# A change to a kernel

A Trainium2 kernel in raw Bass for eight cores. Each change is traced through the code before it is run; then its result is given, and at the end why.

## The inputs

From the reference program:

~~~python
kernel_name = 'mk_seq_postln_d1_jaxref_1024_44a54b'
def setup_inputs(seed: int = 0):
    np.random.seed(seed)
    _w = jnp.asarray
    def _L0_attn_setup():
        import jax, jax.numpy as jnp
        import numpy as np
        import math
        B, T, D = (4, 2048, 1024)
        H = 16
        HD = D // H
        LAT = 128
        ROPE = 32
        EPS = 1e-06
        def rms_norm(x, g):
            rms = jnp.sqrt(jnp.mean(x * x, axis=-1, keepdims=True) + EPS)
            return g * (x / rms)
        key = jax.random.key(seed)
        ks = jax.random.split(key, 7)
        s = lambda fan_in: 1.0 / math.sqrt(fan_in)
        x = jax.random.normal(ks[0], (B, T, D), dtype=jnp.float32)
        Wq = jax.random.normal(ks[1], (D, D), dtype=jnp.float32) * s(D)
        Wkv = jax.random.normal(ks[2], (D, LAT), dtype=jnp.float32) * s(D)
        Wk = jax.random.normal(ks[3], (LAT, H * ROPE), dtype=jnp.float32) * s(LAT)
        Wv = jax.random.normal(ks[4], (LAT, H * (HD - ROPE)), dtype=jnp.float32) * s(LAT)
        Wo = jax.random.normal(ks[5], (D, D), dtype=jnp.float32) * s(D)
        q_g = jnp.ones((HD,), dtype=jnp.float32)
        k_g = jnp.ones((ROPE,), dtype=jnp.float32)
        return {'x': x, 'Wq': Wq, 'Wkv': Wkv, 'Wk': Wk, 'Wv': Wv, 'Wo': Wo, 'q_g': q_g, 'k_g': k_g}
    _L0_attn_in = _L0_attn_setup()
    def _L0_ffn_setup():
        import jax, jax.numpy as jnp
        import numpy as np
        HIDDEN = 1024
        INNER = 4096
        def _weight_quant(w):
            scale = 1.0 / jnp.clip(jnp.mean(jnp.abs(w)), 1e-05)
            wq = jnp.clip(jnp.round(w * scale), -1.0, 1.0) / scale
            return w + jax.lax.stop_gradient(wq - w)
        def _act_quant(x):
            scale = 127.0 / jnp.clip(jnp.max(jnp.abs(x), axis=-1, keepdims=True), 1e-05)
            xq = jnp.clip(jnp.round(x * scale), -128.0, 127.0) / scale
            return x + jax.lax.stop_gradient(xq - x)
        def _bitlinear(x, w):
            return jnp.einsum('bsi,oi->bso', _act_quant(x), _weight_quant(w))
        key = jax.random.key(seed)
        k0, k1, k2, k3 = jax.random.split(key, 4)
        x = jax.random.normal(k0, (4, 2048, HIDDEN), dtype=jnp.float32)
        w_gate = jax.random.normal(k1, (INNER, HIDDEN), dtype=jnp.float32) / np.sqrt(HIDDEN)
        w_up = jax.random.normal(k2, (INNER, HIDDEN), dtype=jnp.float32) / np.sqrt(HIDDEN)
        w_down = jax.random.normal(k3, (HIDDEN, INNER), dtype=jnp.float32) / np.sqrt(INNER)
        return {'x': x, 'w_gate': w_gate, 'w_up': w_up, 'w_down': w_down}
    _L0_ffn_in = _L0_ffn_setup()
    _d = {
        "L0_attn_x": _L0_attn_in["x"],
        "L0_attn_Wq": _L0_attn_in["Wq"],
        "L0_attn_Wkv": _L0_attn_in["Wkv"],
        "L0_attn_Wk": _L0_attn_in["Wk"],
        "L0_attn_Wv": _L0_attn_in["Wv"],
        "L0_attn_Wo": _L0_attn_in["Wo"],
        "L0_attn_q_g": _L0_attn_in["q_g"],
        "L0_attn_k_g": _L0_attn_in["k_g"],
        "L0_ffn_w_gate": _L0_ffn_in["w_gate"],
        "L0_ffn_w_up": _L0_ffn_in["w_up"],
        "L0_ffn_w_down": _L0_ffn_in["w_down"],
    }
    _x0 = _d["L0_attn_x"]
    _d["L0_attn_x"] = jax.random.normal(jax.random.fold_in(jax.random.key(seed), 1), (4, 4096, 1024), dtype=_x0.dtype)
    del _x0
    return _d
~~~

## The kernel

This version passes the check below. Parts that the changes do not touch are left out, as marked.

~~~python
import numpy as np
import concourse.bass as bass
import concourse.mybir as mybir
from contextlib import ExitStack
from concourse.bass_utils import run_bass_kernel_spmd
F32 = mybir.dt.float32
BF16 = mybir.dt.bfloat16
FP8 = mybir.dt.float8e4
I8 = mybir.dt.int8
AF = mybir.ActivationFunctionType
ALU = mybir.AluOpType
AX = mybir.AxisListType.X
MAGIC = float(np.float32(1.5 * 2 ** 23))
T = 4096
D = 1024
OWN = 2048
INNER = 4096
NPT = 3
LAG = 2
NW = 4
QW = 2
KEEP = (5, 7, 4)
RATE = 8.0
T_LOAD = (3.5, 6.0, 4.8)
EARLY = 3
QMM = ([(0, c) for c in range(4)], [(0, c) for c in range(4, 8)] + [(1, c) for c in range(8)])
W_UP = [s for io in range(8) for s in (io, 8 + io)]
W_DOWN = [16 + s for s in range(8)]
class Group:
    def __init__(self, bank, before, late):
        self.done = 0
        self.bank = bank
        self.before = before
        self.out = before + 1
        self.late = late
class Banks:
    def __init__(self, count, ids):
        self.count = count
        self.ids = list(ids)
        self.late = set()
        self.held = set()
        self.i = 0
    def take(self):
        for _ in self.ids:
            b = self.ids[self.i % len(self.ids)]
            self.i += 1
            if b not in self.held:
                self.held.add(b)
                g = Group(b, self.count[b], b in self.late)
                self.count[b] += 1
                return g
        raise RuntimeError("no bank is free")
    def give(self, g):
        self.held.discard(g.bank)
class HSet:
    def __init__(self, index):
        self.index = index
        self.read = [0, 0]
        self.down = [0, 0]
        self.stored = [0, 0]
        self.loads = [0, 0]
        self.fresh = [True, True]
        self.e_fresh = [True, True]
class Plan:
    def __init__(self):
        self.steps = []
        self.count = {b: 0 for b in range(8)}
        self.count["group"] = 0
        self.ring = Banks(self.count, (6, 7))
        self.wready = {}
        self.build()
    def add(self, kind, **of):
        self.steps.append((kind, of))
    def finish(self, g):
        self.count["group"] += 1
        g.done = self.count["group"]
    def build(self):
        add, ring, count = self.add, self.ring, self.count
# ... lines 79 to 92 left out
        stored = [0, 0, 0]
# ... lines 94 to 97 left out
        def may_hold(k, it):
            kind, a, j = it
            if k >= 9:
                return kind == "sum" and (a == 0 and j < 16 - KEEP[0] or a == 1 and j < EARLY)
            if k == 8:
                return kind == "sum" and a == 0
            if a == 1 and kind == "sum" and j < EARLY and st["proj"]:
                return False
            return a < 2 or k in (1, 3, 4, 7) or kind == "sum" and j < 16 - KEEP[2]
# ... lines 107 to 121 left out
        def item_due(lead=2.0):
            if st["item"] >= len(order):
                return False
            it = order[st["item"]]
            if it[0] == "keep":
                return st["dve"] <= st["now"] + lead
            return it in due and due[it] <= st["now"] + lead and st["dve"] <= st["now"] + lead
        def stream_half():
            if st["half"]:
                st["half"].pop()()
            elif st["item"] < len(order):
                stream_step(True)
        def stream_step(split=False):
            if st["half"]:
                st["half"].pop()()
            if st["item"] >= len(order):
                return
            if st["mean"] is not None and not st["proj"]:
                g = ring.take()
                add("mean", a=st["mean"], g=g)
                self.finish(g)
                ring.give(g)
                st["mean"] = None
            it = order[st["item"]]
            st["item"] += 1
            kind, a, b = it
            prefetch()
            k, m = slot_of[it if kind != "keep" else ("sum", a, b)]
            used[k] += 1
            eng = "ACT" if kind == "sum" and b % 2 and st["acts"] else "DVE"
            if eng == "DVE":
                st["dve"] = max(st["dve"], st["now"]) + (2.3 if kind == "sum" else 2.8)
            if kind == "sum":
                add("sum", a=a, b=b, k=k, m=m, eng=eng, abs=st["abs"])
                if eng == "ACT":
                    st["abs"] = (k, used[k])
                else:
                    st["dsum"] = (k, used[k])
                if b == 15:
                    add("wsum", a=a, abs=st["abs"], dsum=st["dsum"])
                    st["mean"] = a
            else:
                n = st["q"]
                add("qscale", a=a, k=k, m=m, n=n)
                st["q"] += 1
            if (kind != "sum" or b < 16 - KEEP[a]) and k in lend:
                slots.append(k)
            prefetch()
            if kind in ("keep", "quant"):
                def clip(use=used[k]):
                    o = n % 3
                    add("quant", k=k, n=n, o=o, stored=stored[o], use=use)
                    stored[o] += 1
                    add("qstore", a=a, b=b, n=n)
                    slab = 8 * a + b // 2
                    if slab in half:
                        self.wready[slab] = tuple(stored)
                    half.add(slab)
                if split:
                    st["half"].append(clip)
                else:
                    clip()
        half = set()
        def lend_slots(ks):
            for k in ks:
                lend.add(k)
                slots.append(k)
            prefetch()
        def withdraw(ks):
            for k in ks:
                lend.discard(k)
                if k in slots:
                    slots.remove(k)
        def take_back(ks):
            withdraw(ks)
            while any(slot_of[it][0] in ks for it in order[st["item"]:] if it in slot_of):
                stream_step()
# ... lines 199 to 203 left out
        def use(b):
            g = Group(b, count[b], False)
            count[b] += 1
            return g
        def latent(c5):
            g = use("p1")
            add("lat", c5=c5, g=g)
            self.finish(g)
            add("kvout", c5=c5, g=g, read=kv_read.get(c5 - 2, 0))
            self.kv[c5] = g
            x_read[c5] = g.done
        def square(g):
            i = n_sq[0] % 4
            n_sq[0] += 1
            add("square", g=g, i=i, read=sq_read[i])
            return i, n_sq[0]
        def query_norm(q):
            g = Group(q["g"].bank, 0, False)
            add("bdq", g=q["g"], i=q["sq"][0], ordinal=q["sq"][1])
            self.finish(g)
            sq_read[q["sq"][0]] = g.done
            add("lnexpq", g=q["g"], done=g.done, n=q["n"])
# ... lines 226 to 297 left out
        def flush():
            while post:
                post.pop(0)()
        def wo_ln1(ti):
            def project(fh):
                g = ring.take()
                add("wo", ti=ti, fh=fh, g=g)
                self.finish(g)
                ring.give(g)
                self.wo_out[2 * ti + fh] = g
            def store():
                add("store1", ti=ti)
                ln_done[0] = ti + 1
            def next_xo():
                if 0 < ti < 15:
                    add("xoload", ti=ti + 1)
# ... lines 314 to 316 left out
        def wo_step(n):
            while wo_pend and n:
                n -= 1
                w = wo_pend.pop(0)
                if w:
                    w()
        def wo_turn(left):
            if not ffn_on[0] or not in_up[0] or len(wo_pend) >= 2 * left - 4:
                wo_step(2)
        in_up = [False]
        recips = []
        def recip():
            if recips:
                add("recip", g16=recips.pop(0))
        def after_den(of):
            add("pv", **of)
            if of["sc"] == of["smax"] - 1:
                if of["gi"] == 0:
                    wo_step(1000)
                g16 = 4 * of["tc"] + of["gi"]
                add("chain", g16=g16)
                recips.append(g16)
# ... lines 339 to 393 left out
        tg_free, hq_n = [None, None], [0, 0]
        xqT_read = [0, 0]
        fetched, factored, n_u, n_q = set(), set(), [0], [0]
        blocks, normed, n_r = [0], [0], [0]
        def wslot(n):
            return more["order"][(n - more["first"]) % len(more["order"])]
        def more_w(new):
            n, old = nwl[0], more["order"]
            more["order"] = new + [wslot(n + k) for k in range(len(old))]
            more["first"] = n
        def ahead():
            return len(more["order"])
        def load_w(upto):
            while nwl[0] < min(upto, len(wlist)):
                n = nwl[0]
                k = wslot(n)
                while wlist[n] not in self.wready:
                    stream_step()
                add("wload", slab=wlist[n], k=k, read=w_read[k], first=w_landed[k] == 0,
                    used=tuple(used))
                w_landed[k] += 1
                w_of[n] = (k, w_landed[k])
                nwl[0] += 1
        def try_prologue(u):
            if u < 8 and u not in fetched and ln_done[0] >= 2 * u + 2:
                add("fetch", u=u, read=xqT_read[u % 2])
                fetched.add(u)
            if u < 8 and u in fetched and u not in factored:
                add("factors", u=u)
                factored.add(u)
            return u < 8 and u in fetched
        def put_stores():
            while later:
                later.pop(0)()
        later = []
        def up(u, hs, tiles, between=(), early=None):
            between = list(between)
            order_up = [(io, i) for io in range(8) for i in tiles]
# ... lines 432 to 467 left out
                        def silu(k=k, g=g, t=n_u[0]):
                            add("silu", k=k, g=g, t=t)
                            ring.give(g)
# ... lines 471 to 474 left out
                def rest(k=k, g=gs[1], g0=gs[0], i=i, io=io):
                    half = io // 2 - 2
                    stored = hs.stored[half] if hs.index < 2 and i == 1 and io >= 4 else 0
                    add("rest", u=u, i=i, io=io, k=k, g=g, g0=g0, hs=hs.index, read=hs.read[i],
                        down=hs.down[i], stored=stored, half=half, first=hs.fresh[i])
                    ring.give(g)
# ... lines 481 to 490 left out
        def tile_parts(u, hs, i):
            out = {}
            n_r[0] += 1
            r = n_r[0]
            def rounded(q):
                kq = n_q[0] % 2
                n_q[0] += 1
                hq_n[kq] += 1
                out[(i, q)] = (kq, hq_n[kq])
                add("qround", u=u, hs=hs.index, q=q, i=i, n=n_q[0] - 1, r=r)
            def stored(q):
                kq, turn = out[(i, q)]
                n = n_q[0] - 1
                add("qpart", u=u, hs=hs.index, q=q, i=i, kq=kq, n=n, turn=turn - 1,
                    down=hs.down[i], fresh=hs.e_fresh[i], r=r)
                if q == 3:
                    hs.read[i] = 2 * n_q[0]
                    hs.e_fresh[i] = False
            def first():
                add("scales", u=u, tiles=(i,))
                rounded(0)
            def later_part(q):
                stored(q)
                if q < 3:
                    rounded(q + 1)
            return [first] + [lambda q=q: later_part(q) for q in range(4)], out
        def quant_parts(u, hs, tiles, by_tile=False):
            out = {}
            n_r[0] += 1
            r = n_r[0]
            def part(q, i):
                kq = n_q[0] % 2
                n_q[0] += 1
                hq_n[kq] += 1
                add("qround", u=u, hs=hs.index, q=q, i=i, n=n_q[0] - 1, r=r)
                add("qpart", u=u, hs=hs.index, q=q, i=i, kq=kq, n=n_q[0] - 1, turn=hq_n[kq] - 1,
                    down=hs.down[i], fresh=hs.e_fresh[i], r=r)
                out[(i, q)] = (kq, hq_n[kq])
                if q == 3:
                    hs.read[i] = 2 * n_q[0]
                    if hs.index == 2:
                        hs.read = [2 * n_q[0]] * 2
                    hs.e_fresh[i] = False
            order = [(q, i) for i in tiles for q in range(4)] if by_tile else [
                (q, i) for q in range(4) for i in tiles]
            parts = [lambda q=q, i=i: part(q, i) for q, i in order]
            one = parts[0]
            parts[0] = lambda: (add("scales", u=u, tiles=tiles), one())
            return parts, out
        def down(u, hs, tiles, out, between=()):
            between = list(between)
            flush()
            evicted = {}
            for fh in range(2):
                acc = {i: ring.take() for i in tiles}
                for kk in range(4):
                    load_w(nw[0] + ahead())
                    w = w_of[nw[0]]
                    nw[0] += 1
                    for _ in range(2 if fh == 0 or len(tiles) == 1 else 0):
                        if between:
                            between.pop(0)()
                    if fh == 0 and kk == 3:
                        for i in tiles:
                            hs.loads[i] += 1
                            add("x1load", u=u, i=i, hs=hs.index, read=hs.read[1],
                                stored=hs.stored[i])
                    for i in tiles:
                        g = acc[i]
                        for part in range(2):
                            add("down", i=i, fh=fh, hs=hs.index, kk=kk, part=part, w=w, g=g,
                                ready=out[(i, kk)])
                            if part == 0:
                                flush()
                            else:
                                blocks[0] += 1
                                if kk == 3:
                                    add("evict", u=u, i=i, fh=fh, g=g, hs=hs.index,
                                        m=hs.loads[i], block=blocks[0])
                                    ring.give(g)
                                    evicted[(i, fh)] = g
                            yield 4
                    w_read[w[0]] = (0, blocks[0])
            for i in tiles:
                hs.down[i] = blocks[0]
            if hs.index < 2:
                hs.down = [blocks[0], 0]
            add("norm2", hs=hs.index, tiles=tiles, groups=evicted)
            def store(i, n):
                add("ystore", ti=2 * u + i, i=i, hs=hs.index, n=n)
                hs.stored[i] += 1
            for i in tiles:
                normed[0] += 1
                later.append(lambda i=i, n=normed[0]: store(i, n))
            yield 0
        def ffn():
# ... lines 587 to 589 left out
            while 320 - n_step[0] > 32:
# ... lines 591 to 597 left out
                in_up[0] = False
                while st["item"] < len(order) or st["half"]:
                    stream_step()
                while first:
                    first.pop(0)()
                second, out2 = tile_parts(u, setA, 1)
                yield from down(u, setA, (0,), out, second)
                yield from down(u, setA, (1,), out2)
                u += 1
            wlist[nw[0] + 16:] = (W_UP + W_DOWN) * (7 - u) + W_DOWN
# ... lines 608 to 656 left out
        for _ in ffn_it:
            pass
class Waits:
    def __init__(self, engine):
        self.engine = engine
        self.passed = {}
    def wait_ge(self, sem, value):
        if value > self.passed.get(id(sem), 0):
            self.passed[id(sem)] = value
            self.engine.wait_ge(sem, value)
def build_nc():
    nc = bass.Bass("TRN2", target_bir_lowering=False)
    dx = nc.dram_tensor("xt", [8, 128, 4096], F32, kind="ExternalInput").ap()
    dxo = nc.dram_tensor("xo", [OWN, D], F32, kind="ExternalInput").ap()
    dwq = nc.dram_tensor("wq", [4, 128, 2048], F32, kind="ExternalInput").ap()
    dwkv = nc.dram_tensor("wkv", [128, 1024], F32, kind="ExternalInput").ap()
    dwk = nc.dram_tensor("wk", [128, 512], F32, kind="ExternalInput").ap()
    dwv = nc.dram_tensor("wv", [128, 512], F32, kind="ExternalInput").ap()
    dwo = nc.dram_tensor("woef", [128, 4096], F32, kind="ExternalInput").ap()
    dwf = nc.dram_tensor("wffn", [24, 128, 4096], F32, kind="ExternalInput").ap()
    dgc = nc.dram_tensor("gcol", [128, 2], F32, kind="ExternalInput").ap()
    dgr = nc.dram_tensor("grow", [128, 64], F32, kind="ExternalInput").ap()
    dhf = nc.dram_tensor("hflag", [128, 1], F32, kind="ExternalInput").ap()
    dy = nc.dram_tensor("y", [OWN, D], F32, kind="ExternalOutput").ap()
    sW = nc.dram_tensor("scr_w", [24, 128, 1024], F32, kind="Internal").ap()
    sx1 = nc.dram_tensor("scr_x1", [OWN, D], F32, kind="Internal").ap()
    sxq = nc.dram_tensor("scr_xq", [OWN, D], BF16, kind="Internal").ap()
    P = Plan()
    steps = P.steps
    es = ExitStack()
    with es:
        sem = lambda n: es.enter_context(nc.semaphore(n))
        sb = lambda name, shape, dt: es.enter_context(nc.sbuf_tensor(name, shape, dt))
        psb = lambda name, shape, dt: es.enter_context(nc.psum_tensor(name, shape, dt))
# ... lines 691 to 718 left out
        R = sb("R", [128, 17408], F32)
        S = sb("S", [128, 8192], F32)
        rv = lambda a, n: R[:, a:a + n]
# ... lines 722 to 724 left out
        x1one = [rv(8192 + 1024 * k, 1024) for k in range(2)]
        wbuf4 = [rv(10240 + 1024 * k, 1024) for k in range(NW)]
        hm = [rv(14336 + 512 * k, 512) for k in range(2)]
        hq = [rv(15360 + 512 * k, 512).bitcast(BF16) for k in range(2)]
        tg = [rv(16384 + 512 * k, 512) for k in range(2)]
        fw = [rv(2048 * k, 2048) for k in range(8)] + [S[:, 4096:6144], S[:, 6144:8192]]
        fq4 = [qb[:, 512 * k:512 * k + 512] for k in range(3)]
        fq = [q.bitcast(FP8) for q in fq4]
# ... lines 733 to 741 left out
        xqT = [S[:, 1024 * k:1024 * k + 1024].bitcast(BF16) for k in range(2)]
        woef = S[:, 2048:4096].bitcast(BF16)
        r_t = [S[:, 4096:5120], sb("r_t1", [128, D], F32)[:]]
        n_t = S[:, 5120:6144]
        xq_t = S[:, 6144:6656].bitcast(BF16)
        outcT = S[:, 6656:7680].bitcast(BF16)
        dsb = S[:, 7680:8192]
        dT = S[:, 5120:5632]
        dTc = dT.rearrange("p (b r) -> p b r", r=32)
# ... lines 751 to 753 left out
        ab = lambda name, shape, dt: att.enter_context(nc.sbuf_tensor(name, shape, dt))
# ... lines 755 to 758 left out
        PT = [PTs[:, 2048 * k:2048 * k + 2048] for k in range(NPT)]
# ... lines 760 to 768 left out
        hqT = [[hAE, hA[0][:, 0:2048].bitcast(BF16)], [hBE, hB[0][:, 0:2048].bitcast(BF16)], h1T]
# ... lines 770 to 789 left out
        s_n1, s_q1 = sem("normed1"), sem("quantized1")
        s_xo = [sem("xo_in0"), sem("xo_in1")]
        s_x1 = [sem("x1_out0"), sem("x1_out1")]
        s_xq = sem("xq_out")
        s_xqT = [sem("xqT_in0"), sem("xqT_in1")]
        s_xs = sem("x_scales")
        s_wf = [sem(f"slab_in{k}") for k in range(NW + QW + 8)]
        s_th, s_r = sem("tanh"), sem("h_scales")
        s_hm, s_hq = sem("h_rounded"), sem("h_quantized")
        s_hT = [sem("hqT_in0"), sem("hqT_in1")]
        s_dn = sem("down_block")
        s_x1l = [[sem(f"x1_in{a}{i}") for i in range(2)] for a in range(3)]
        s_y = sem("normed2")
        s_Y = [[sem(f"y_out{a}{i}") for i in range(2)] for a in range(3)]
        def tensor_program(pe):
            w = Waits(pe)
            def empty(g):
                if g.late and g.bank < 4:
                    w.wait_ge(s_exp, 640)
                elif g.late:
                    w.wait_ge((s_den, s_pvc)[g.bank - 4], 16)
                elif not g.before:
                    w.wait_ge(s_pair["p3"], P.pair_uses[3])
                w.wait_ge(s_free[g.bank], g.before)
            for kind, o in steps:
# ... lines 815 to 879 left out
                elif kind == "score":
# ... lines 881 to 884 left out
                    else:
                        w.wait_ge(s_exp, 2 * n if o["split"] else 2 * n - 1 + o["pair"])
                    j0 = sc // 2
                    kc = ((2 * (j0 // 4) + sc % 2) * 4 + gi) * 512 + (j0 % 4) * 128
# ... lines 889 to 932 left out
                elif kind == "up":
                    g, u, i = o["g"], o["u"], o["i"]
                    k, m = o["w"]
                    if o["part"] == 0:
                        w.wait_ge(s_xqT[i], 16 * (u + 1))
                        w.wait_ge(s_wf[k], 16 * m)
                        empty(g)
                    for c in range(4 * o["part"], 4 * o["part"] + 4):
                        mm = pe.matmul(bank[g.bank],
                                       xqT[u % 2][:, i * 1024 + c * 128:i * 1024 + c * 128 + 128],
                                       wbuf[k][:, c * 512:(c + 1) * 512],
                                       start=(c == 0), stop=(c == 7))
                        if c == 7:
                            mm.then_inc(s_wk, 1)
                elif kind == "down":
# ... lines 948 to 950 left out
                    if o["part"] == 0:
                        w.wait_ge(s_wf[k], 16 * m)
                        w.wait_ge(s_hT[kq], 16 * turn)
                        if kk == 0:
                            empty(g)
                    for c in range(4 * o["part"], 4 * o["part"] + 4):
                        ic = kk * 8 + c
                        mm = pe.matmul(bank[g.bank],
                                       hqT[o["hs"]][i][:, ic * 128:ic * 128 + 128],
                                       wbuf[k][:, c * 512:(c + 1) * 512],
                                       start=(ic == 0), stop=(ic == 31))
                        if c == 7:
                            mm.then_inc(s_dn, 1)
        def scalar_program(act):
            w = Waits(act)
            n_th = 0
            for kind, o in steps:
# ... lines 968 to 981 left out
                elif kind == "lnexpq":
                    g, n = o["g"], o["n"]
                    w.wait_ge(s_wk, o["done"])
                    if n:
                        w.wait_ge(s_pair["p3" if n % 2 else "p2"], (n + 1) // 2)
                    act.activation(rsb[1], wide[g.bank][:, 512:1024], AF.Ln, bias=epsc[:, 0:1],
                                   scale=1.0 / 64.0).then_inc(s_ln, 1)
# ... lines 989 to 998 left out
                elif kind == "exp":
# ... lines 1000 to 1003 left out
                    if o["edge"] == 2:
                        w.wait_ge(s_sc, 2 * n + 2)
                        act.activation(PTr[n % NPT][:, :, stc:stc + 128],
                                       PSr[:, :, stc:stc + 128], AF.Exp,
                                       bias=hidM[:, 0:1]).then_inc(s_exp, 1 if stc < 384 else 2)
                        if stc < 384:
                            act.activation(PTr[n % NPT][:, :, stc + 128:512],
# ... lines 1011 to 1039 left out
        def vector_program(dve):
            w = Waits(dve)
            n_vec = 0
            n_agg = n_am = 0
            s_of, agg_of = {}, {}
            w.wait_ge(s_small, 48)
            dve.scalar_tensor_tensor(gq, gcol[:, 0:1], 0.125, gcol[:, 1:2],
# ... lines 1047 to 1052 left out
            dve.tensor_scalar_mul(negM, negM,
                                  -1.01 * 0.125 * 8.0 * float(np.sqrt(32.0))).then_inc(s_gq, 1)
            dve.tensor_scalar(hidM, hflag, 1.0, 1e4, ALU.subtract, ALU.mult).then_inc(s_gq, 1)
            w.wait_ge(s_gq, 5)
            dve.tensor_add(hidM, hidM, negM).then_inc(s_gq, 1)
            for kind, o in steps:
# ... lines 1059 to 1085 left out
                elif kind == "quant":
                    k, n, q = o["k"], o["n"], o["o"]
                    w.wait_ge(s_used[k], o["use"])
                    w.wait_ge(s_fqo[q], 16 * o["stored"])
                    dve.tensor_scalar(fq[q], fi, 1.0, None, ALU.min,
                                      saturate=False).then_inc(s_fi, 1)
# ... lines 1092 to 1146 left out
                elif kind == "stats1":
                    ti = o["ti"]
                    rt = r_t[ti % 2]
                    for hh in range(2):
                        g = P.wo_out[2 * ti + hh]
                        w.wait_ge(s_free[g.bank], g.out)
                        dve.bn_stats(st6[:, 6 * hh:6 * hh + 6],
                                     rt[:, hh * 512:hh * 512 + 512]).then_inc(s_vec, 1)
                        n_vec += 1
                    w.wait_ge(s_vec, n_vec)
# ... lines 1157 to 1165 left out
                elif kind == "quant1":
# ... lines 1167 to 1179 left out
                    dve.tensor_scalar_mul(sm[:, 2:3], sm[:, 1:2], 127.0).then_inc(s_vec, 1)
                    n_vec += 1
                    w.wait_ge(s_vec, n_vec)
                    dve.tensor_scalar(n_t, rt, sm[:, 2:3], MAGIC, ALU.mult,
                                      ALU.add).then_inc(s_vec, 1)
                    n_vec += 1
                    w.wait_ge(s_vec, n_vec)
                    w.wait_ge(s_xq, 16 * ti)
                    dve.tensor_scalar(xq_t, n_t, MAGIC, 127.0, ALU.subtract,
                                      ALU.min).then_inc(s_q1, 1)
                elif kind == "swgu":
                    w.wait_ge(s_wst, 4)
                    dve.scalar_tensor_tensor(swgu, swb[:, 0:1], 0.5, swb[:, 1:2], ALU.mult,
                                             ALU.mult).then_inc(s_vec, 1)
                    n_vec += 1
                elif kind == "factors":
                    u = o["u"]
                    sl = slice(2 * u, 2 * u + 2)
                    w.wait_ge(s_q1, 2 * u + 2)
                    dve.tensor_scalar_mul(xsC[:, sl], xsA[:, sl], 1.0 / 127.0).then_inc(s_vec, 1)
                    n_vec += 1
# ... lines 1201 to 1215 left out
                elif kind == "rest":
# ... lines 1217 to 1220 left out
                    w.wait_ge(s_hm, o["read"])
                    w.wait_ge(s_dn, o["down"])
                    w.wait_ge(s_Y[o["hs"]][o["half"]], 16 * o["stored"])
                    if o["first"] and o["hs"] == 0:
                        w.wait_ge(s_used[2 * i + io // 4], P.used[2 * i + io // 4])
                        w.wait_ge(s_wk, P.proj_done)
                    elif o["first"] and o["hs"] == 1:
                        w.wait_ge(s_pv, 320)
                    dve.tensor_mul(hh, tg[k], bank[g.bank]).then_inc(s_free[g.bank], 1)
                    w.wait_ge(s_free[g.bank], g.out)
                    p = 16 * (u % 2) + 8 * i + io
# ... lines 1232 to 1235 left out
                elif kind == "scales":
# ... lines 1237 to 1239 left out
                    sl = slice(2 * u + i0, 2 * u + i1)
                    w.wait_ge(s_vec, n_am)
                    dve.tensor_reduce(f(0), am[:, p + 8 * i0:p + 8 * i1].rearrange(
                        "p (i n) -> p i n", n=8), AX, ALU.max).then_inc(s_vec, 1)
# ... lines 1244 to 1261 left out
                    for i in o["tiles"]:
                        s_of[2 * u + i] = n_vec
                elif kind == "qpart":
                    n, kq = o["n"], o["kq"]
                    w.wait_ge(s_hT[kq], 16 * o["turn"])
                    for hh in range(2):
                        w.wait_ge(s_hm, 2 * n + hh + 1)
                        dve.tensor_scalar(hq[kq][:, hh * 512:hh * 512 + 512], hm[hh], MAGIC, 127.0,
                                          ALU.subtract, ALU.min).then_inc(s_hq, 1)
                elif kind == "evict":
                    g, u, i, a = o["g"], o["u"], o["i"], o["hs"]
                    half = x1[a][i][:, o["fh"] * 512:o["fh"] * 512 + 512]
                    p = 16 * (u % 2) + 8 + i
# ... lines 1275 to 1279 left out
                elif kind == "norm2":
                    xx = x1[o["hs"]]
                    for i in o["tiles"]:
                        p = 1 + i
                        for hh in range(2):
                            g = o["groups"][(i, hh)]
                            w.wait_ge(s_free[g.bank], g.out)
                            dve.bn_stats(st6[:, 12 * p + 6 * hh:12 * p + 6 * hh + 6],
                                         xx[i][:, hh * 512:hh * 512 + 512]).then_inc(s_vec, 1)
                            n_vec += 1
                        w.wait_ge(s_vec, n_vec)
# ... lines 1291 to 1294 left out
                    for i in o["tiles"]:
# ... lines 1296 to 1300 left out
        def gpsimd_program(pool):
# ... lines 1302 to 1321 left out
            for j in range(4):
# ... lines 1323 to 1326 left out
                done = pool.affine_select(at, at, [[0, 32]], ALU.is_ge, 0.0, base=32 * j + 31,
                                          channel_multiplier=-1)
                done.then_inc(s_const if j == 3 else s_bd, 1)
                if j < 3:
                    w.wait_ge(s_bd, 2 * j + 2)
            def factor(p):
                pool.tensor_scalar(mv[:, 4 * p + 3:4 * p + 4], mv[:, 4 * p + 1:4 * p + 2], 1e-5,
                                   None, ALU.add).then_inc(s_add, 1)
                w.wait_ge(s_add, n_agg)
                pool.tensor_tensor(mv[:, 4 * p + 2:4 * p + 3], mv[:, 4 * p + 3:4 * p + 4],
                                   mhalf, ALU.pow).then_inc(s_pw, 1)
            for kind, o in steps:
# ... lines 1339 to 1357 left out
                elif kind == "stats1":
                    n_agg += 1
                    w.wait_ge(s_agg, n_agg)
                    factor(0)
                elif kind == "norm2":
                    for i in o["tiles"]:
                        n_agg += 1
                        w.wait_ge(s_agg, n_agg)
                        factor(1 + i)
                elif kind == "qround":
# ... lines 1368 to 1372 left out
                    for hh in range(2):
                        cs = o["q"] * 1024 + hh * 512
                        w.wait_ge(s_hq, 2 * (n - 1) + hh + 1)
                        pool.tensor_scalar(hm[hh], hset[o["hs"]][i][:, cs:cs + 512],
                                           fs[:, p + 6 + i:p + 7 + i], MAGIC, ALU.mult,
                                           ALU.add).then_inc(s_hm, 1)
        def sync_program(sp):
            w = Waits(sp)
            sp.dma_start(out=gcol, in_=dgc).then_inc(s_small, 16)
            sp.dma_start(out=grow, in_=dgr).then_inc(s_small, 16)
            sp.dma_start(out=hflag, in_=dhf).then_inc(s_small, 16)
            stored = [[0, 0], [0, 0], [0, 0]]
            def load_xo(ti):
                sp.dma_start(out=r_t[ti % 2],
                             in_=dxo[ti * 128:ti * 128 + 128, :]).then_inc(s_xo[ti % 2], 16)
            for kind, o in steps:
                if kind == "load":
# ... lines 1390 to 1393 left out
                    w.wait_ge(s_wk, o["ready"])
                    sp.dma_start(out=fw[k], in_=src).then_inc(s_ld[k], 16)
                elif kind == "qstore":
                    a, b, n = o["a"], o["b"], o["n"]
# ... lines 1398 to 1404 left out
                elif kind == "store1":
                    ti = o["ti"]
                    w.wait_ge(s_n1, ti + 1)
                    sp.dma_start(out=sx1[ti * 128:ti * 128 + 128, :],
                                 in_=r_t[ti % 2]).then_inc(s_x1[ti % 2], 16)
                    w.wait_ge(s_q1, ti + 1)
                    sp.dma_start(out=sxq[ti * 128:ti * 128 + 128, :],
                                 in_=xq_t).then_inc(s_xq, 16)
                elif kind == "xoload":
                    ti = o["ti"]
                    w.wait_ge(s_x1[ti % 2], 16 * (ti // 2))
                    load_xo(ti)
                elif kind == "fetch":
                    u = o["u"]
                    w.wait_ge(s_xq, 16 * (2 * u + 2))
                    w.wait_ge(s_wk, P.proj_done)
                    w.wait_ge(s_wk, o["read"])
                    for i in range(2):
                        ti = 2 * u + i
                        sp.dma_start_transpose(
                            out=xqT[u % 2][:, i * 1024:(i + 1) * 1024].rearrange(
                                "p (c n) -> p c n", c=8),
                            in_=sxq[ti * 128:ti * 128 + 128, :]).then_inc(s_xqT[i], 16)
                elif kind == "wload":
                    k, slab = o["k"], o["slab"]
                    if o["first"] and k < NW:
# ... lines 1431 to 1441 left out
                    w.wait_ge(s_dn, o["read"][1])
                    sp.dma_start(out=wbuf4[k], in_=sW[slab]).then_inc(s_wf[k], 16)
                elif kind == "qpart":
                    q, i, kq, a = o["q"], o["i"], o["kq"], o["hs"]
                    w.wait_ge(s_hq, 2 * o["n"] + 2)
                    w.wait_ge(s_dn, o["down"])
                    if o["fresh"] and a == 0:
                        w.wait_ge(s_used[4], P.used[4])
                        w.wait_ge(s_wk, P.proj_done)
                    elif o["fresh"] and a == 1:
                        w.wait_ge(s_pv, 320)
                    sp.dma_start_transpose(
                        out=hqT[a][i][:, q * 1024:(q + 1) * 1024].rearrange(
                            "p (c n) -> p c n", c=8), in_=hq[kq]).then_inc(s_hT[kq], 16)
                elif kind == "x1load":
                    u, i, a = o["u"], o["i"], o["hs"]
                    ti = 2 * u + i
# ... lines 1459 to 1468 left out
            for a in range(3):
                for i in range(2):
                    w.wait_ge(s_Y[a][i], 16 * stored[a][i])
        s_bd = sem("bd_steps")
        with nc.Block() as blk:
# ... lines 1474 to 1479 left out
_NC_CACHE = None
def _get_nc():
    global _NC_CACHE
    if _NC_CACHE is None:
        _NC_CACHE = build_nc()
    return _NC_CACHE
def kernel(L0_attn_x, L0_attn_Wq, L0_attn_Wkv, L0_attn_Wk, L0_attn_Wv, L0_attn_Wo,
           L0_attn_q_g, L0_attn_k_g, L0_ffn_w_gate, L0_ffn_w_up, L0_ffn_w_down):
    x = np.asarray(L0_attn_x, dtype=np.float32)
    wq = np.asarray(L0_attn_Wq, dtype=np.float32)
    wq = np.ascontiguousarray(
        wq.reshape(D, 4, 4, 2, 32).transpose(0, 1, 3, 2, 4).reshape(D, D))
    fold = lambda a: np.ascontiguousarray(
        a.reshape(-1, 128, a.shape[1]).transpose(1, 0, 2).reshape(128, -1))
    wq = np.stack([fold(wq[:, 256 * gi:256 * gi + 256]) for gi in range(4)])
    wkv = fold(np.asarray(L0_attn_Wkv, dtype=np.float32))
# ... lines 1496 to 1501 left out
    gcol = np.ascontiguousarray(np.stack([np.tile(qg, 4), np.tile(kg, 4)], axis=1))
    grow = np.ascontiguousarray(np.tile(np.concatenate([qg, kg])[None, :], (128, 1)))
    wg = np.asarray(L0_ffn_w_gate, dtype=np.float32).T
    wu = np.asarray(L0_ffn_w_up, dtype=np.float32).T
    wd = np.asarray(L0_ffn_w_down, dtype=np.float32).T
    wffn = np.stack([fold(w[:, s * 512:(s + 1) * 512]) for w in (wg, wu) for s in range(8)]
                    + [fold(wd[k * 1024:(k + 1) * 1024, f * 512:(f + 1) * 512])
                       for f in range(2) for k in range(4)])
    in_maps = []
    for core in range(8):
        b, h = core // 2, core % 2
        blocks = x[b].reshape(16, 2, 128, D)
# ... lines 1514 to 1530 left out
~~~

## The check

Each version is built for the chip and then run in the instruction-level simulator with its race detector on. The run must end, and the outputs must be finite and agree with the reference within bounds. A version can fail by a data race, a semaphore race, a deadlock, NaN or inf, wrong values, a read of memory that it has not written, or a refusal by the build. The simulator fills memory that was never written with NaN and refuses most reads of bytes that still belong to an earlier tile. The race detector takes semaphore waits and drains, with what follows from them, as order. Queue order serves between TensorE's matmuls and transposes, except in the row-tile case below; on another engine it does not order a compute instruction's write after an earlier compute instruction's read, whatever the distance. It also counts as data races, when nothing orders them, two engines on one PSUM bank and 32-partition quadrant, reads included; two matmuls from different row tiles of one tiling mode into one bank and quadrant; and two Pool instructions in which different Q7 cores both read or both write the same 16 partitions, the cores being counted from each operand's start partition. A wait on an engine's compute instruction covers its earlier compute instructions. Most reads of SBUF or PSUM bytes last written under another tensor's name are refused, padding included.

## Change 1, to the kernel above

~~~diff
--- before.py
+++ after.py
@@ -501,19 +501,24 @@
             def stored(q):
                 kq, turn = out[(i, q)]
                 n = n_q[0] - 1
-                add("qpart", u=u, hs=hs.index, q=q, i=i, kq=kq, n=n, turn=turn - 1,
-                    down=hs.down[i], fresh=hs.e_fresh[i], r=r)
+                add("qpart", kq=kq, n=n, turn=turn - 1)
+                back.append(lambda: add("hload", hs=hs.index, q=q, i=i, kq=kq, n=n, turn=turn,
+                                        down=hs.down[i], fresh=fresh))
                 if q == 3:
                     hs.read[i] = 2 * n_q[0]
                     hs.e_fresh[i] = False
+            fresh, back = hs.e_fresh[i], []
             def first():
                 add("scales", u=u, tiles=(i,))
                 rounded(0)
             def later_part(q):
-                stored(q)
+                if q:
+                    back.pop()()
+                if q < 4:
+                    stored(q)
                 if q < 3:
                     rounded(q + 1)
-            return [first] + [lambda q=q: later_part(q) for q in range(4)], out
+            return [first] + [lambda q=q: later_part(q) for q in range(5)], out
         def quant_parts(u, hs, tiles, by_tile=False):
             out = {}
             n_r[0] += 1
@@ -523,8 +528,13 @@
                 n_q[0] += 1
                 hq_n[kq] += 1
                 add("qround", u=u, hs=hs.index, q=q, i=i, n=n_q[0] - 1, r=r)
-                add("qpart", u=u, hs=hs.index, q=q, i=i, kq=kq, n=n_q[0] - 1, turn=hq_n[kq] - 1,
-                    down=hs.down[i], fresh=hs.e_fresh[i], r=r)
+                n, turn = n_q[0] - 1, hq_n[kq]
+                if back:
+                    back.pop()()
+                add("qpart", kq=kq, n=n, turn=turn - 1)
+                back.append(lambda fresh=hs.e_fresh[i]: add(
+                    "hload", hs=hs.index, q=q, i=i, kq=kq, n=n, turn=turn, down=hs.down[i],
+                    fresh=fresh))
                 out[(i, q)] = (kq, hq_n[kq])
                 if q == 3:
                     hs.read[i] = 2 * n_q[0]
@@ -534,11 +544,14 @@
             order = [(q, i) for i in tiles for q in range(4)] if by_tile else [
                 (q, i) for q in range(4) for i in tiles]
             parts = [lambda q=q, i=i: part(q, i) for q, i in order]
+            back = []
+            parts.append(lambda: back.pop()())
             one = parts[0]
             parts[0] = lambda: (add("scales", u=u, tiles=tiles), one())
             return parts, out
         def down(u, hs, tiles, out, between=()):
             between = list(between)
+            turns = -(-len(between) // 4)
             flush()
             evicted = {}
             for fh in range(2):
@@ -547,7 +560,7 @@
                     load_w(nw[0] + ahead())
                     w = w_of[nw[0]]
                     nw[0] += 1
-                    for _ in range(2 if fh == 0 or len(tiles) == 1 else 0):
+                    for _ in range(turns):
                         if between:
                             between.pop(0)()
                     if fh == 0 and kk == 3:
@@ -598,10 +611,14 @@
                 in_up[0] = False
                 while st["item"] < len(order) or st["half"]:
                     stream_step()
-                while first:
+                second, out2 = tile_parts(u, setA, 1)
+                if u == 0:
                     first.pop(0)()
-                second, out2 = tile_parts(u, setA, 1)
-                yield from down(u, setA, (0,), out, second)
+                    first.pop(0)()
+                    yield -24
+                while u and first:
+                    first.pop(0)()
+                yield from down(u, setA, (0,), out, first + second)
                 yield from down(u, setA, (1,), out2)
                 u += 1
             wlist[nw[0] + 16:] = (W_UP + W_DOWN) * (7 - u) + W_DOWN
@@ -680,7 +697,8 @@
     dy = nc.dram_tensor("y", [OWN, D], F32, kind="ExternalOutput").ap()
     sW = nc.dram_tensor("scr_w", [24, 128, 1024], F32, kind="Internal").ap()
     sx1 = nc.dram_tensor("scr_x1", [OWN, D], F32, kind="Internal").ap()
-    sxq = nc.dram_tensor("scr_xq", [OWN, D], BF16, kind="Internal").ap()
+    sxq = nc.dram_tensor("scr_xq", [16, 128, D], BF16, kind="Internal").ap()
+    shq = nc.dram_tensor("scr_hq", [64, 128, D], BF16, kind="Internal").ap()
     P = Plan()
     steps = P.steps
     es = ExitStack()
@@ -725,7 +743,7 @@
         x1one = [rv(8192 + 1024 * k, 1024) for k in range(2)]
         wbuf4 = [rv(10240 + 1024 * k, 1024) for k in range(NW)]
         hm = [rv(14336 + 512 * k, 512) for k in range(2)]
-        hq = [rv(15360 + 512 * k, 512).bitcast(BF16) for k in range(2)]
+        hz = [rv(15360 + 512 * k, 512).bitcast(BF16) for k in range(2)]
         tg = [rv(16384 + 512 * k, 512) for k in range(2)]
         fw = [rv(2048 * k, 2048) for k in range(8)] + [S[:, 4096:6144], S[:, 6144:8192]]
         fq4 = [qb[:, 512 * k:512 * k + 512] for k in range(3)]
@@ -744,6 +762,13 @@
         r_t = [S[:, 4096:5120], sb("r_t1", [128, D], F32)[:]]
         n_t = S[:, 5120:6144]
         xq_t = S[:, 6144:6656].bitcast(BF16)
+        hq = xq_t
+        xz = S[:, 5632:6144].bitcast(BF16)
+        apart = lambda z: z.rearrange("p (q t c) -> p c q t", q=4, c=8)
+        groups = lambda z: z.rearrange("p (a n) -> p a n", a=4)
+        turned = lambda d: d.rearrange("(a x) (q n) -> (x q) a n", a=4, q=4)
+        blocks = lambda z: z.rearrange("p (c q t) -> p c q t", q=4, t=32)
+        chunk = lambda z, c: z.rearrange("p (m c) -> p c m", c=8)[:, c]
         outcT = S[:, 6656:7680].bitcast(BF16)
         dsb = S[:, 7680:8192]
         dT = S[:, 5120:5632]
@@ -796,6 +821,8 @@
         s_wf = [sem(f"slab_in{k}") for k in range(NW + QW + 8)]
         s_th, s_r = sem("tanh"), sem("h_scales")
         s_hm, s_hq = sem("h_rounded"), sem("h_quantized")
+        s_hS = [sem("hz_out0"), sem("hz_out1")]
+        s_hz, s_xz = sem("h_transposed"), sem("x_transposed")
         s_hT = [sem("hqT_in0"), sem("hqT_in1")]
         s_dn = sem("down_block")
         s_x1l = [[sem(f"x1_in{a}{i}") for i in range(2)] for a in range(3)]
@@ -939,7 +966,7 @@
                         empty(g)
                     for c in range(4 * o["part"], 4 * o["part"] + 4):
                         mm = pe.matmul(bank[g.bank],
-                                       xqT[u % 2][:, i * 1024 + c * 128:i * 1024 + c * 128 + 128],
+                                       chunk(xqT[u % 2][:, i * 1024:i * 1024 + 1024], c),
                                        wbuf[k][:, c * 512:(c + 1) * 512],
                                        start=(c == 0), stop=(c == 7))
                         if c == 7:
@@ -956,7 +983,7 @@
                     for c in range(4 * o["part"], 4 * o["part"] + 4):
                         ic = kk * 8 + c
                         mm = pe.matmul(bank[g.bank],
-                                       hqT[o["hs"]][i][:, ic * 128:ic * 128 + 128],
+                                       chunk(hqT[o["hs"]][i][:, kk * 1024:kk * 1024 + 1024], c),
                                        wbuf[k][:, c * 512:(c + 1) * 512],
                                        start=(ic == 0), stop=(ic == 31))
                         if c == 7:
@@ -1040,7 +1067,7 @@
         def vector_program(dve):
             w = Waits(dve)
             n_vec = 0
-            n_agg = n_am = 0
+            n_agg = n_am = n_hz = n_xz = 0
             s_of, agg_of = {}, {}
             w.wait_ge(s_small, 48)
             dve.scalar_tensor_tensor(gq, gcol[:, 0:1], 0.125, gcol[:, 1:2],
@@ -1180,13 +1207,17 @@
                     dve.tensor_scalar_mul(sm[:, 2:3], sm[:, 1:2], 127.0).then_inc(s_vec, 1)
                     n_vec += 1
                     w.wait_ge(s_vec, n_vec)
+                    w.wait_ge(s_xq, 16 * ti)
                     dve.tensor_scalar(n_t, rt, sm[:, 2:3], MAGIC, ALU.mult,
                                       ALU.add).then_inc(s_vec, 1)
                     n_vec += 1
                     w.wait_ge(s_vec, n_vec)
-                    w.wait_ge(s_xq, 16 * ti)
+                    w.wait_ge(s_hz, n_hz)
                     dve.tensor_scalar(xq_t, n_t, MAGIC, 127.0, ALU.subtract,
                                       ALU.min).then_inc(s_q1, 1)
+                    w.wait_ge(s_q1, ti + 1)
+                    dve.transpose(apart(xz), blocks(xq_t)).then_inc(s_xz, 1)
+                    n_xz += 1
                 elif kind == "swgu":
                     w.wait_ge(s_wst, 4)
                     dve.scalar_tensor_tensor(swgu, swb[:, 0:1], 0.5, swb[:, 1:2], ALU.mult,
@@ -1263,11 +1294,16 @@
                         s_of[2 * u + i] = n_vec
                 elif kind == "qpart":
                     n, kq = o["n"], o["kq"]
-                    w.wait_ge(s_hT[kq], 16 * o["turn"])
+                    w.wait_ge(s_hz, n_hz)
+                    w.wait_ge(s_xz, n_xz)
                     for hh in range(2):
                         w.wait_ge(s_hm, 2 * n + hh + 1)
-                        dve.tensor_scalar(hq[kq][:, hh * 512:hh * 512 + 512], hm[hh], MAGIC, 127.0,
+                        dve.tensor_scalar(hq[:, hh * 512:hh * 512 + 512], hm[hh], MAGIC, 127.0,
                                           ALU.subtract, ALU.min).then_inc(s_hq, 1)
+                    w.wait_ge(s_hq, 2 * n + 2)
+                    w.wait_ge(s_hS[kq], 16 * o["turn"])
+                    dve.transpose(apart(hz[kq]), blocks(hq)).then_inc(s_hz, 1)
+                    n_hz += 1
                 elif kind == "evict":
                     g, u, i, a = o["g"], o["u"], o["i"], o["hs"]
                     half = x1[a][i][:, o["fh"] * 512:o["fh"] * 512 + 512]
@@ -1407,9 +1443,8 @@
                     w.wait_ge(s_n1, ti + 1)
                     sp.dma_start(out=sx1[ti * 128:ti * 128 + 128, :],
                                  in_=r_t[ti % 2]).then_inc(s_x1[ti % 2], 16)
-                    w.wait_ge(s_q1, ti + 1)
-                    sp.dma_start(out=sxq[ti * 128:ti * 128 + 128, :],
-                                 in_=xq_t).then_inc(s_xq, 16)
+                    w.wait_ge(s_xz, ti + 1)
+                    sp.dma_start(out=sxq[ti], in_=xz).then_inc(s_xq, 16)
                 elif kind == "xoload":
                     ti = o["ti"]
                     w.wait_ge(s_x1[ti % 2], 16 * (ti // 2))
@@ -1421,10 +1456,8 @@
                     w.wait_ge(s_wk, o["read"])
                     for i in range(2):
                         ti = 2 * u + i
-                        sp.dma_start_transpose(
-                            out=xqT[u % 2][:, i * 1024:(i + 1) * 1024].rearrange(
-                                "p (c n) -> p c n", c=8),
-                            in_=sxq[ti * 128:ti * 128 + 128, :]).then_inc(s_xqT[i], 16)
+                        sp.dma_start(out=groups(xqT[u % 2][:, i * 1024:(i + 1) * 1024]),
+                                     in_=turned(sxq[ti])).then_inc(s_xqT[i], 16)
                 elif kind == "wload":
                     k, slab = o["k"], o["slab"]
                     if o["first"] and k < NW:
@@ -1442,17 +1475,20 @@
                     w.wait_ge(s_dn, o["read"][1])
                     sp.dma_start(out=wbuf4[k], in_=sW[slab]).then_inc(s_wf[k], 16)
                 elif kind == "qpart":
+                    n, kq = o["n"], o["kq"]
+                    w.wait_ge(s_hz, n + 1)
+                    sp.dma_start(out=shq[n], in_=hz[kq]).then_inc(s_hS[kq], 16)
+                elif kind == "hload":
                     q, i, kq, a = o["q"], o["i"], o["kq"], o["hs"]
-                    w.wait_ge(s_hq, 2 * o["n"] + 2)
+                    w.wait_ge(s_hS[kq], 16 * o["turn"])
                     w.wait_ge(s_dn, o["down"])
                     if o["fresh"] and a == 0:
                         w.wait_ge(s_used[4], P.used[4])
                         w.wait_ge(s_wk, P.proj_done)
                     elif o["fresh"] and a == 1:
                         w.wait_ge(s_pv, 320)
-                    sp.dma_start_transpose(
-                        out=hqT[a][i][:, q * 1024:(q + 1) * 1024].rearrange(
-                            "p (c n) -> p c n", c=8), in_=hq[kq]).then_inc(s_hT[kq], 16)
+                    sp.dma_start(out=groups(hqT[a][i][:, q * 1024:(q + 1) * 1024]),
+                                 in_=turned(shq[o["n"]])).then_inc(s_hT[kq], 16)
                 elif kind == "x1load":
                     u, i, a = o["u"], o["i"], o["hs"]
                     ti = 2 * u + i
@@ -1489,6 +1525,8 @@
     wq = np.asarray(L0_attn_Wq, dtype=np.float32)
     wq = np.ascontiguousarray(
         wq.reshape(D, 4, 4, 2, 32).transpose(0, 1, 3, 2, 4).reshape(D, D))
+    spread = lambda a: np.ascontiguousarray(
+        a.reshape(-1, 4, 32, a.shape[1]).transpose(2, 1, 0, 3).reshape(128, -1))
     fold = lambda a: np.ascontiguousarray(
         a.reshape(-1, 128, a.shape[1]).transpose(1, 0, 2).reshape(128, -1))
     wq = np.stack([fold(wq[:, 256 * gi:256 * gi + 256]) for gi in range(4)])
@@ -1504,8 +1542,8 @@
     wg = np.asarray(L0_ffn_w_gate, dtype=np.float32).T
     wu = np.asarray(L0_ffn_w_up, dtype=np.float32).T
     wd = np.asarray(L0_ffn_w_down, dtype=np.float32).T
-    wffn = np.stack([fold(w[:, s * 512:(s + 1) * 512]) for w in (wg, wu) for s in range(8)]
-                    + [fold(wd[k * 1024:(k + 1) * 1024, f * 512:(f + 1) * 512])
+    wffn = np.stack([spread(w[:, s * 512:(s + 1) * 512]) for w in (wg, wu) for s in range(8)]
+                    + [spread(wd[k * 1024:(k + 1) * 1024, f * 512:(f + 1) * 512])
                        for f in range(2) for k in range(4)])
     in_maps = []
     for core in range(8):
~~~

### Trace

1. Hunks in diff order.
 - `tile_parts`: `qpart` loses its load; a new step `hload` is queued in `back` and emitted one part later; the list grows from 5 to 6.
 - `quant_parts`: same split, 9 parts for two tiles instead of 8.
 - `down`: `turns = ceil(len(between)/4)` pops per `kk`, in both halves.
 - `ffn`: at u = 0 two parts of `first` run, then a yield, and the rest goes into `down`.
 - DRAM: `scr_xq` reshaped, new `scr_hq` [64,128,1024].
 - SBUF: `hz` takes the place of `hq`; `hq` becomes `xq_t` (S 6144:6656); `xz` is S 5632:6144, the second half of `n_t`.
 - Semaphores: new `s_hS[2]`, `s_hz`, `s_xz`.
 - PE: stationary operands go through `chunk`.
 - DVE: `quant1` and `qpart` each add a `dve.transpose`; the wait `s_hT[kq]` in `qpart` goes away.
 - SP: `fetch`, `qpart` and `hload` become plain DMAs; `store1` now stores `xz`.
 - Host: `wffn` uses `spread`.

2. Layout. `blocks(xq_t)` is [128,8,4,32], contiguous. `apart(xz)` has the same shape, with c at stride 1, q at 256 and t at 8. The Trainium skill (VectorE) gives DVE transposes as independent 32×32 blocks. Hence xz[32a+j, 256q+8x+c] = xq[32a+x, 128c+32q+j]. `turned` merges (x q): x has stride 1024 = 4·256, so destination partition 4j+q reads 256 elements in each of four groups a. `chunk(z,c)` takes every eighth element, 128 tokens in order 32a+x. On partition 4j+q the feature is therefore 128c+32q+j. `spread` puts weight row 128c+32q+j on partition 4j+q at free offset 512c. The two agree for up and for down. Ternary quantization is elementwise with a mean, so permuting rows is harmless.

3. Indices. `shq[n]`: 8 u × 2 tiles × 4 parts gives n = 0..63, inside 64. `n = n_q[0] - 1` in `stored(q)` follows `rounded(q)` with no other rounding between them, since `first` is exhausted before `second`. The numbers match.

4. Is `xz` overwritten before its store ends? `quant1` waits `s_xq, 16 * ti` ahead of writing `n_t`, and `xz` is `n_t`'s second half. The store of tile ti-1 waits `s_xz >= ti`, so this wait also covers the transpose that read `xq_t`. Only one xq store is ever in flight. `dT` ends at 5632 and does not touch `xz`. For the printed accesses this closes.

5. Is `hq`, now `xq_t`, safe between two users on DVE? `qpart` waits `s_hz, n_hz` and `s_xz, n_xz` before writing; `quant1` waits `s_hz, n_hz` and, through `s_xq`, the last `xz` transpose. Inside `qpart`, `s_hq, 2n+2` precedes the transpose. `hz[kq]` is rewritten after `s_hS[kq] >= 16*(turn-1)`, which covers its previous store. Users of S 6144:6656 late in the FFN would stand in lines left out; none printed conflicts.

6. Is the DRAM read ordered? `hload` n waits `s_hS[kq] >= 16*turn`, and the SP order is store 0, hload 0, store 1, hload 1, and so on. When hload n waits, store n+2 has not been issued, so `s_hS` has a single filler. This closes.

7. Order of steps at u = 0. `first` has 6 parts; two run early: scales, round 0, qpart 0, round 1. `first + second` is 4 + 6 = 10, so `turns` is 3.
 - kk=0: hload 0, qpart 1, round 2; hload 1, qpart 2, round 3; hload 2, qpart 3.
 - kk=1: hload 3, then the first two parts of `second`.
 - kk=2 and kk=3: the rest of `second`.
 `out[(0,3)]` exists before kk=3 asks for it. Slab loads at kk=1 wait for the block of kk=0, whose `hload` 0 is already ahead on SP. Each wait points to an earlier step, so no cycle appears. For u > 0, all six parts of `first` run before `down`, and `second` has 6 with `turns` 2, done by kk=2.

8. `hs.down[i]` is now read when `back` is popped. For setA it holds the previous round's block count, since `down` updates it only at its end; tile 1 with 0 follows tile 0's wait on the same SP stream. The overwrite of `hqT` is guarded.

9. Removed wait: `w.wait_ge(s_hT[kq], 16 * o["turn"])` on DVE. It protected the old `hq` from being rewritten while its DMA read it. What else did it do? Before, load n+2 (same kq) waited for `s_hq`, which DVE raised only after load n had raised `s_hT[kq]` fully. So the loads sharing one `s_hT[kq]` were serialized.
 After the change, take n = 0 and n = 2, both kq = 0. SP performs hload 0 (`s_hT[0]` += 16), waits `s_hz >= 2`, issues store 1, waits `s_hS[1] >= 16`, issues hload 1, waits `s_hz >= 3`, issues store 2, waits `s_hS[0] >= 32`, and issues hload 2 (`s_hT[0]` += 16).
 Does any of these follow from hload 0's end? DVE's `qpart` 2 waits `s_hz`, `s_xz`, `s_hm`, `s_hq` and `s_hS[0] >= 16`. The last is store 0, not hload 0. Pool's `qround` waits only `s_hq` in the printed part. `s_dn` with `down` = 0 gives nothing at u = 0, and the fresh waits concern the earlier phase. No printed wait on SP, DVE or Pool uses `s_hT`; only PE waits on it.

10. The reader is PE: `w.wait_ge(s_hT[kq], 16 * turn)` with turn = 1 for kk=0. Both hload 0 and hload 2 may be in flight, each adding up to 16. The DMA page of the Trainium skill says completion is not FIFO per issuing engine, and that two DMAs in flight on one semaphore can satisfy a wait before the first has landed. SP's queue order therefore does not help. The wait for 16 can be met by different increments.

11. Could PE's progress order them by another route? At u = 0 hload 0 and hload 2 are both emitted in the `between` pops of kk=0, before any `down` matmul step and with no slab load between them. At u > 0 all four loads of `first` are emitted before `down`. `s_dn` there names blocks of the previous round. The pair stays unordered every round, for kq = 1 as well (hload 1 and 3).

12. Operand rules. The plain DMAs have 128 partitions outermost, runs of at least 512 bytes and bf16 on both sides, so no cast. `chunk` is a strided bf16 read in SBUF, with one row per partition in dim 0. The transposes read and write SBUF bf16 from partition 0. None of these is refused by a stated rule. Left-out parts of `up` and `ffn` decide how the longer `quant_parts` list is drained; the finding does not need them.

13. Weighing. Layout, buffer reuse and step order trace through correctly, and timing would likely give right values in practice. The loss of serialization on `s_hT[kq]` is present on every schedule: two loads without order between them raise the semaphore that PE waits on at an intermediate value. The forecast is a semaphore race, first at the `down` of u = 0.

Verdict before the run: it fails with a semaphore race (chance of passing: 10 in 100).

### Result

The version passed the check. It also gave the right result on a Trainium2 chip.

## Why change 1 passed

A near version deadlocked:

~~~text
DeadlockException: Deadlock detected!
simulate(): machine quiescent with 5 timeline(s) still parked — deadlock:
  Core 0: PE is stuck at I-8884 (EventSemaphore, just before kernel.py:984): hqT_in1 (Sem203) is 496 and must be >= 512. Everything found on this core that adds to it has run; SP I-15803 (DMACopy, kernel.py:1489) is the last in program order.
  Core 0: SP is stuck at I-15822 (EventSemaphore, just before kernel.py:1501): normed2 (Sem211) is 14 and must be >= 15. DVE I-11973 (TensorScalarPtr, kernel.py:1333) would add 1, but comes 20 instructions after I-11953, where DVE is stuck; 1 more instruction would add to it.
[cut]
~~~

From that version to this one:

~~~diff
--- before.py
+++ after.py
@@ -552,4 +552,5 @@
         def down(u, hs, tiles, out, between=()):
             between = list(between)
+            turns = -(-len(between) // 4)
             flush()
             evicted = {}
@@ -560,5 +561,5 @@
                     w = w_of[nw[0]]
                     nw[0] += 1
-                    for _ in range(2 if fh == 0 or len(tiles) == 1 else 0):
+                    for _ in range(turns):
                         if between:
                             between.pop(0)()
~~~

Two places could have broken it.

First, `quant_parts` for two tiles now has nine parts, because `parts.append(lambda: back.pop()())` adds the last `hload`. The old loop ran two parts per `kk` only at `fh == 0` when two tiles were passed: 2 × 4 = 8. The ninth was never called. `turns = -(-len(between) // 4)` gives 3, so all nine run by the third `kk`. The near version's PE found `hqT_in1` at 496, needing 512, with every incrementer already run. Half of the 64 loads use each `kq`, and 32 × 16 = 512, so exactly one load is missing. SP then waits on `normed2` downstream.

Second, loads n and n+2 share `s_hT[kq]`. SP issues hload n, then store n+1, and waits for that store's `s_hS` before hload n+1. The deciding rule is the Trainium skill's (DMA): a semaphore increment lands only after every earlier write from its SDMA engine, across queues. Both transfers have 128 rows outermost, so likely both use k = 16, and the store's full 16 covers hload n. That the detector counts it so is likely; the message names no pair.

The trace in hindsight. Step 10 went wrong: "SP's queue order therefore does not help." It applied the page's warnings without their conditions: the non-FIFO example has a later transfer on fewer engines than the earlier one, and the shared-semaphore case needs both transfers in flight at once, which step 10 assumed of hload 0 and hload 2. Step 6 had already written the order store, hload, store, hload. Computing k for `shq[n]` and `turned(shq[o["n"]])`, 128 rows each, and reading the page's ordering of increments would have shown that `s_hS[1] >= 16` covers hload 0. Step 9's claim that nothing follows from hload 0's end, and step 11's "unordered every round", fall with it. The second of them carried the forecast in step 13.

Step 12 left the draining of the longer list to unseen lines. For a list handed to `down` the printed loop settles it: step 1 had counted nine parts, and nine against the old eight was the count to make. No step made it, so the real risk went unvisited.

To carry over. When a split step lengthens a list that another loop drains, count its entries against the pops for each tile count. Before calling two DMAs on one semaphore unordered, check whether a wait on a DMA issued between them, over the same SDMA engines, covers the first.
